# A change to a kernel

A Trainium2 kernel in raw Bass. Each change is traced through the code before it is run; then its result is given, and at the end why.

## The inputs

From the reference program:

~~~python
kernel_name = 'mk_adaln_ffn_d1_seqx_r4_d19bf0'
~~~

The reference program's inputs, by name, type and shape:

~~~text
x: float32 [128, 64, 1024]
itok_B_8_3872: int32 [128]
L0_cond_log_dt: float32 [64]
L0_cond_C: float32 [64, 64, 2]
L0_cond_log_A_real: float32 [64, 64]
L0_cond_A_imag: float32 [64, 64]
L0_cond_D: float32 [64]
L0_ffn_W_base: float32 [1024, 1024]
L0_ffn_b_base: float32 [1024]
L0_ffn_W_router: float32 [8, 1024]
L0_ffn_A: float32 [8, 16, 1024]
L0_ffn_B: float32 [8, 1024, 16]
~~~

## The kernel

This version passes the check below. Parts that the changes do not touch are left out, as marked.

~~~python
from contextlib import ExitStack
import math
import numpy as np
import concourse.bass as bass
from concourse import mybir
F32 = mybir.dt.float32
F32R = mybir.dt.float32r
I32 = mybir.dt.int32
AX_X = mybir.AxisListType.X
ALU = mybir.AluOpType
ACT = mybir.ActivationFunctionType
P = 128
BANK = 512
MAGIC = 1.5 * 2.0 ** 23
LOG2E = 1.0 / math.log(2.0)
LN2_HI = 0.693359375
LN2_LO = math.log(2.0) - LN2_HI
TWO_PI_1 = 6.28125
TWO_PI_2 = math.floor((2 * math.pi - TWO_PI_1) * 2.0 ** 20) / 2.0 ** 20
TWO_PI_3 = 2 * math.pi - TWO_PI_1 - TWO_PI_2
PI_BELOW = 3.1415925
def s4d_lora_ffn(nc, x, lengths, log_dt, C, log_A_real, A_imag, D, W_base, b_base, W_router, A_lora, B_lora, out):
    B, H, L = x.shape
    N = A_imag.shape[1]
    E, R, _ = A_lora.shape
    O = W_base.shape[0]
    ER = E * R
    NC = L // P
    HALF = NC // 2
    HC = HALF * P
# ... lines 31 to 38 left out
    UNROLL = 4
    GP = UNROLL // 2
    NPOS = P + 1
    LAM_RE, FCOL, LAM_IM = P, NPOS, 2 * NPOS
    TROW = 2 * NPOS + 2
    KROW = 2 * P
    ROUTE_STEPS, GEN_STEPS, TAB_STEPS, KSUM_STEPS = 10, 6, 6, 2
# ... lines 46 to 51 left out
    with ExitStack() as ctx:
        def sb(name, shape, dt=F32):
            return ctx.enter_context(nc.sbuf_tensor(name, shape, dt))
        def sem(name):
            return ctx.enter_context(nc.semaphore(name))
# ... lines 57 to 60 left out
        bias_rows = sb("bias_rows", [P, O])
        mask_rows = sb("mask_rows", [P, L])
        mask_cols = sb("mask_cols", [P, NC, P])
# ... lines 64 to 68 left out
        parity = sb("parity", [P, 2])
        signs = sb("signs", [P, 2, GP])
        coef = sb("coef", [P, 5, HP])
        d_rows = sb("d_rows", [2, HP])
        x_slot = sb("x_slot", [P, UNROLL, L])
# ... lines 74 to 79 left out
        tab = sb("tab", [P, UNROLL, TROW])
# ... lines 81 to 93 left out
        before = sb("before", [P, E, E])
# ... lines 95 to 101 left out
        cur = sb("cur", [P, 5, GP])
        theta = sb("theta", [P, GP, NPOS])
        turns = sb("turns", [P, GP, NPOS])
        decay = sb("decay", [P, GP, NPOS])
        sines = sb("sines", [P, GP, NPOS])
        cosines = sb("cosines", [P, GP, NPOS])
        term_a = sb("term_a", [P, GP, NPOS])
        term_b = sb("term_b", [P, GP, NPOS])
        comb = sb("comb", [P, 2, GP, TROW])
        k_full = sb("k_full", [2, GP, P])
        k_split = sb("k_split", [2, 2, GP, P], F32R)
        stage = sb("stage", [P, 4, L])
        nat = sb("nat", [N, 5, 2, N])
# ... lines 115 to 121 stand in the diff
        len_row = sb("len_row", [P, P], I32)
        len_rowf = sb("len_rowf", [P, P])
        chunk_pos = sb("chunk_pos", [P, NC])
        zeros = state[0:H, 0:2, :]
        router_stage = ym[0:E, :, :].rearrange("e c n -> e (c n)")
# ... lines 127 to 129 left out
        ps_y = [bank(f"ps_y{s}") for s in range(2)]
        ps_u = [bank(f"ps_u{s}") for s in range(2)]
        ps_h = bank("ps_h")
        k_bank = ps_h[0:2, P:P + GP * P]
        params_in = sem("params_in")
        lens_in = sem("lens_in")
        bias_in = sem("bias_in")
# ... lines 137 to 142 left out
        masks_ready = sem("masks_ready")
        pool_chain = sem("pool_chain")
        dve_chain = sem("dve_chain")
        half_angle = sem("half_angle")
        half_sin = sem("half_sin")
        nat_ready = sem("nat_ready")
        nat_turned = sem("nat_turned")
        coef_ready = sem("coef_ready")
# ... lines 151 to 157 stand in the diff
        decay_arg = sem("decay_arg")
        sincos_ready = sem("sincos_ready")
        tab_chain = sem("tab_chain")
        comb_ready = sem("comb_ready")
        tab_stored = sem("tab_stored")
        k_summed = sem("k_summed")
        ksum_chain = sem("ksum_chain")
        k_ready = sem("k_ready")
        k_stored = sem("k_stored")
        x_loaded = [sem(f"x_loaded{i}") for i in range(UNROLL)]
        tab_loaded = [sem(f"tab_loaded{i}") for i in range(UNROLL)]
# ... lines 169 to 198 left out
        NB = O // P
        blocks = [(W_base[P * i:P * (i + 1), :], P * i) for i in range(NB)]
        blocks.append((A_lora.rearrange("e r d -> (e r) d"), O))
        units = [(i, col, c0) for i, (_, col) in enumerate(blocks) for c0 in (0, HALF)]
        B_UNIT = len(units)
# ... lines 204 to 213 stand in the diff
                pe.wait_ge(stage_in[blk % 4], 16 * (blk // 4 + 1))
                for k in range(HALF):
                    mm = pe.transpose(dst[:, k * P:(k + 1) * P], stage[:, blk % 4, (c0 + k) * P:(c0 + k + 1) * P],
                                      ident[:])
            elif u < B_UNIT + 2:
                pe.wait_ge(stage_in[b_slot], 16 * (len(blocks) // 4) + 16 * E)
                for k in range(HALF):
                    c = (u - B_UNIT) * HALF + k
                    mm = pe.transpose(dst[:, k * P:(k + 1) * P], stage[:, b_slot, c * P:(c + 1) * P], ident[:])
            else:
                pe.wait_ge(router_in, 16)
                for c in range(NC):
                    mm = pe.transpose(dst[:, c * E:(c + 1) * E], router_stage[:, c * P:(c + 1) * P], ident[0:E, 0:E])
            mm.then_inc(wt_turned, 1)
        def unit_views(u):
            src = unit_bank[u % 4]
            if u < B_UNIT:
                _, col, c0 = units[u]
                return (src[:].rearrange("p (c n) -> p c n", c=HALF), w_hi[:, c0:c0 + HALF, col:col + P],
                        w_lo[:, c0:c0 + HALF, col:col + P], 1.0)
            if u < B_UNIT + 2:
                at = (u - B_UNIT) * HC
                return src[:], b2_hi[:, at:at + HC], b2_lo[:, at:at + HC], SCALING
            return (src[:, 0:NC * E].rearrange("p (c n) -> p c n", c=NC), w_hi[:, :, O + ER:COLS],
                    w_lo[:, :, O + ER:COLS], 1.0)
        def tab_source(h):
            return tab_dram[h, :, 0:TROW - 1]
        def toeplitz_source(h):
# ... lines 242 to 247 stand in the diff
        @block.sync
        def _(sp):
            def load_tab(h, j):
                sp.dma_start(tab[:, j, 0:TROW - 1], tab_source(h)).then_inc(tab_loaded[j], 16)
            def load_toep(h, j):
                sp.dma_start(toep[:, j, :, :].bitcast(F32), toeplitz_source(h)).then_inc(toep_loaded[j], 16)
            def store_tables(g):
                sp.wait_ge(comb_ready, g + 1)
                for par in range(2):
                    for half in range(2):
                        dst = bass.AP(tab_dram, (g * UNROLL + par) * (P * TROW) + half * N * TROW,
                                      [[TROW, N], [2 * P * TROW, GP], [1, TROW - 1]])
                        sp.dma_start(dst, comb[N * par:N * (par + 1), half, :, 0:TROW - 1]).then_inc(tab_stored, 16)
                sp.wait_ge(tab_stored, 64 * g + 64)
            def store_k(g):
                sp.wait_ge(k_ready, 2 * g + 2)
                for part in range(2):
                    dst = bass.AP(k_dram, (g * UNROLL) * (2 * KROW) + part * KROW + P,
                                  [[2 * KROW, 2], [4 * KROW, GP], [1, P]])
                    sp.dma_start(dst, k_split[:, part, :, :].bitcast(F32)).then_inc(k_stored, 16)
                sp.wait_ge(k_stored, 32 * g + 32)
            sp.dma_start(lin[:, 0:N], log_A_real).then_inc(params_in, 16)
            sp.dma_start(lin[:, N:N + 1], log_dt.rearrange("(h o) -> h o", o=1)).then_inc(params_in, 16)
            sp.dma_start(aim[:], A_imag).then_inc(params_in, 16)
            sp.dma_start(cc[:], C).then_inc(params_in, 16)
            sp.dma_start(len_col[:], lengths.rearrange("(b o) -> b o", o=1)).then_inc(lens_in, 16)
            sp.dma_start(len_row[:], bass.AP(lengths.tensor, 0, [[0, P], [1, B]])).then_inc(lens_in, 16)
# ... lines 275 to 284 stand in the diff
                sp.wait_ge(wt_turned, 2 * (i - 4) + 2)
                if i < len(blocks):
                    sp.dma_start(stage[:, i % 4, :], blocks[i][0]).then_inc(stage_in[i % 4], 16)
                else:
# ... lines 289 to 309 stand in the diff
                if not last or j + 3 < UNROLL:
                    load_tab(i + 3, (j + 3) % UNROLL)
                if j == 2 and not last:
                    store_k(g)
                if not last or j + 2 < UNROLL:
                    load_toep(i + 2, (j + 2) % UNROLL)
                for s in range(3):
                    sp.wait_ge(out_ready[s], i + 1)
                sp.dma_start(out[:, i, :], x_slot[:, j, :]).then_inc(stored[j], 16)
            with sp.Fori(0, H // UNROLL - 1) as t:
                for j in range(UNROLL):
                    i = UNROLL * t + j
                    head(i, j, t + 1)
                    sp.wait_ge(stored[j], 16 * t + 16)
                    sp.dma_start(x_slot[:, j, :], x[:, i + UNROLL, :]).then_inc(x_loaded[j], 16)
            for j in range(UNROLL):
                head(H - UNROLL + j, j, last=True)
            for j in range(UNROLL):
                sp.wait_ge(stored[j], 16 * (H // UNROLL))
        @block.gpsimd
        def _(pool):
            count = [0]
            def link(ins):
                count[0] += 1
                ins.then_inc(pool_chain, 1)
                pool.wait_ge(pool_chain, count[0])
# ... lines 336 to 341 left out
            pool.memset(half_pi[:], math.pi / 2).then_inc(const_ready, 1)
            iota(pos[:], [[1, NPOS]]).then_inc(const_ready, 1)
            link(pool.memset(parity[:], 0.0))
            pool.memset(signs[:, 0, :], 1.0)
            pool.memset(signs[:, 1, :], -1.0)
            iota(rank_limit[:], [[1, E]], base=3 - E).then_inc(const_ready, 1)
            link(pool.memset(lower[:], 1.0))
            pool.affine_select(out=lower[:], in_=lower[:], compare_op=ALU.is_gt, fill=0.0, base=0,
                               pattern=[[1, E], [-1, E]], channel_multiplier=0).then_inc(const_ready, 1)
            pool.wait_ge(const_ready, 5)
            link(pool.memset(parity[0:N, 0:1], 1.0))
            pool.memset(parity[N:P, 1:2], 1.0).then_inc(const_ready, 1)
            pool.wait_ge(const_ready, 6)
            pool.memset(zeros, 0.0).then_inc(zeros_ready, 1)
            iota(chunk_pos[:], [[P, NC]], channel=1)
# ... lines 357 to 407 stand in the diff
            with pool.Fori(0, H // UNROLL - 1) as t:
                for j in range(UNROLL):
                    i = UNROLL * t + j
                    if j == 0:
                        decay_argument(t + 1)
# ... lines 413 to 419 stand in the diff
        @block.scalar
        def _(act):
# ... lines 422 to 427 stand in the diff
                act.activation(decay[:], decay[:], ACT.Exp).then_inc(sincos_ready, 1)
            def group_sincos(g):
                act.wait_ge(angle_ready, 2 * g + 1)
                act.activation(sines[:], theta[:], ACT.Sin).then_inc(sincos_ready, 1)
                act.wait_ge(angle_ready, 2 * g + 2)
                act.activation(cosines[:], turns[:], ACT.Sin, scale=-1.0, bias=half_pi[:]).then_inc(sincos_ready, 1)
            def split_u(i, j):
                for half in range(2):
                    act.wait_ge(u_turned, 2 * i + half + 1)
                    c = slice(half * HALF, (half + 1) * HALF)
                    act.activation(u_hi[:, j % 2, c, :], ps_u[half][:].rearrange(chunked, c=HALF),
                                   ACT.Copy).then_inc(u_hi_ready, 1)
            def split_gf(i, j):
                act.wait_ge(g_turned, i + 1)
                act.activation(g_hi[:], ps_h[:, 0:P], ACT.Copy).then_inc(gf_hi_ready, 1)
                act.activation(f_hi[:, j % 2, :], tab[:, j % UNROLL, FCOL + 1:FCOL + NPOS],
                               ACT.Copy).then_inc(gf_hi_ready, 1)
            def copy_v(i):
                act.wait_ge(v_done, i + 1)
                act.activation(state[:, 0:HALF, :], ps_u[0][:].rearrange(chunked, c=HALF), ACT.Copy)
                act.activation(state[:, HALF:NV, :], ps_u[1][:, 0:(NV - HALF) * P].rearrange(chunked, c=NV - HALF),
                               ACT.Copy).then_inc(v_copied, 1)
            def cross_terms(i, j, c):
# ... lines 451 to 454 left out
                lam = tab[:, j % UNROLL, LAM_IM:LAM_IM + 1]
                act.activation(cross[0:N, :], state[N:P, c - 1, :], ACT.Copy, scale=lam[N:P])
                act.activation(cross[N:P, :], state[0:N, c - 1, :], ACT.Copy, scale=lam[0:N]).then_inc(cross_ready, 1)
            def split_state(i, half):
                a, b = (0, HALF - 1) if half == 0 else (HALF - 1, NV)
                act.wait_ge(state_chain, STATE_STEPS * i + 2 * (b - 1))
                act.activation(s_hi[:, a:b, :], state[:, a:b, :], ACT.Copy).then_inc(s_hi_ready, 1)
            def states(i, j, half):
                for c in ((1, 2) if half == 0 else range(3, NV)):
                    cross_terms(i, j, c)
                split_state(i, half)
            def split_y(i, half):
# ... lines 467 to 491 stand in the diff
            split_gf(1, 1)
            split_y(0, 0)
            split_y(0, 1)
            copy_v(1)
            act.wait_ge(conv_done, 2)
            split_u(2, 2)
            act.wait_ge(tab_loaded[2], 16)
            split_gf(2, 2)
            def head(i, j, t=None):
# ... lines 501 to 505 left out
                if j == 0 and t is not None:
                    group_decay(t + 1)
# ... lines 508 to 513 left out
                act.activation(hwt_hi[:], ps_h[:, 0:P], ACT.Copy).then_inc(hwt_hi_ready, 1)
# ... lines 515 to 517 left out
                if i_left(i, 3):
                    act.wait_ge(conv_done, 2 * i + 4)
                    split_u(i + 3, j + 3)
                    loads = 16 * (H // UNROLL) if t is None else 16 * t + 16 + 16 * ((j + 3) // UNROLL)
                    act.wait_ge(tab_loaded[(j + 3) % UNROLL], loads)
                    split_gf(i + 3, j + 3)
            with act.Fori(0, H // UNROLL - 1) as t:
                for j in range(UNROLL):
                    head(UNROLL * t + j, j, t)
            for i in range(H - UNROLL, H):
                head(i, i % UNROLL)
# ... lines 529 to 565 stand in the diff
                wide = [P, GP, NPOS]
                if 1 < n < 8:
                    dve.wait_ge(gen_chain, GEN_STEPS * g + n - 1)
                if n == 0:
                    if not first:
                        dve.wait_ge(comb_ready, g)
                    dve.tensor_copy(cur[:], coef[:, :, bass.ds(GP * g, GP)]).then_inc(cur_ready, 1)
                elif n == 1:
                    dve.wait_ge(cur_ready, g + 1)
                    dve.tensor_tensor(theta[:], cur[:, 1, :].unsqueeze(2).broadcast_to(wide),
                                      pos[:].unsqueeze(1).broadcast_to(wide), ALU.mult).then_inc(gen_chain, 1)
                elif n == 2:
                    dve.tensor_scalar(turns[:], theta[:], 1 / (2 * math.pi), MAGIC, ALU.mult,
                                      ALU.add).then_inc(gen_chain, 1)
                elif n == 3:
                    dve.tensor_scalar(turns[:], turns[:], -MAGIC, None, ALU.add, ALU.bypass).then_inc(gen_chain, 1)
                elif n < 7:
                    part = (TWO_PI_1, TWO_PI_2, TWO_PI_3)[n - 4]
                    dve.scalar_tensor_tensor(out=theta[:], in0=turns[:], scalar=-part, in1=theta[:], op0=ALU.mult,
                                             op1=ALU.add).then_inc(gen_chain, 1)
                elif n == 7:
                    dve.tensor_scalar(theta[:], theta[:], -PI_BELOW, PI_BELOW, ALU.max,
                                      ALU.min).then_inc(angle_ready, 1)
# ... lines 589 to 598 stand in the diff
                                      ALU.add).then_inc(ksum_chain, 1)
                elif n == 2:
                    dve.wait_ge(ksum_chain, KSUM_STEPS * g + 2)
                    dve.tensor_copy(k_split[:, 0, :, :], k_full[:]).then_inc(k_ready, 1)
                else:
                    dve.wait_ge(k_ready, 2 * g + 1)
                    dve.tensor_tensor(k_split[:, 1, :, :], k_full[:], k_split[:, 0, :, :].bitcast(F32),
                                      ALU.subtract).then_inc(k_ready, 1)
            def weight_low(u):
# ... lines 608 to 614 stand in the diff
                    c = slice(half * HALF, (half + 1) * HALF)
                    dve.tensor_tensor(u_lo[:, j % 2, c, :], ps_u[half][:].rearrange(chunked, c=HALF),
                                      u_hi[:, j % 2, c, :].bitcast(F32), ALU.subtract).then_inc(u_lo_ready, 1)
            def split_gf(i, j):
                dve.wait_ge(gf_hi_ready, 2 * i + 2)
                dve.tensor_tensor(g_lo[:], ps_h[:, 0:P], g_hi[:].bitcast(F32), ALU.subtract).then_inc(gf_lo_ready, 1)
                dve.tensor_tensor(f_lo[:, j % 2, :], tab[:, j % UNROLL, FCOL + 1:FCOL + NPOS],
                                  f_hi[:, j % 2, :].bitcast(F32), ALU.subtract).then_inc(gf_lo_ready, 1)
            def states(i, j, half, g=None):
                for c in ((1, 2) if half == 0 else range(3, NV)):
# ... lines 625 to 629 left out
                    dve.scalar_tensor_tensor(out=state[:, c, :], in0=state[:, c - 1, :],
                                             scalar=tab[:, j % UNROLL, LAM_RE:LAM_RE + 1], in1=state[:, c, :],
                                             op0=ALU.mult, op1=ALU.add).then_inc(state_chain, 1)
# ... lines 633 to 640 left out
                    dve.tensor_tensor(state[:, c, :], state[:, c, :], cross[:], ALU.add).then_inc(state_chain, 1)
                a, b = (0, HALF - 1) if half == 0 else (HALF - 1, NV)
                dve.wait_ge(s_hi_ready, 2 * i + half + 1)
                dve.tensor_tensor(s_lo[:, a:b, :], state[:, a:b, :], s_hi[:, a:b, :].bitcast(F32),
                                  ALU.subtract).then_inc(s_lo_ready, 1)
            def mask_y(i, half):
                dve.wait_ge(conv_done, 2 * i + half + 1)
                c = slice(half * HALF, (half + 1) * HALF)
                dve.tensor_tensor(ym[:, c, :], ps_y[half][:].rearrange(chunked, c=HALF),
                                  mask_cols[:, c, :], ALU.mult).then_inc(y_masked, 1)
            def split_y(i, half):
                dve.wait_ge(y_hi_ready, 2 * i + half + 1)
                c = slice(half * HALF, (half + 1) * HALF)
                dve.tensor_tensor(y_lo[:, c, :], ym[:, c, :], y_hi[:, c, :].bitcast(F32),
                                  ALU.subtract).then_inc(y_lo_ready, 1)
            def route(i):
                done = [0]
                def then(ins):
                    done[0] += 1
                    ins.then_inc(route_chain, 1)
                    dve.wait_ge(route_chain, ROUTE_STEPS * i + done[0])
# ... lines 662 to 664 left out
                dve.tensor_scalar(below[:], logit[:], top[:, 0:1], None, ALU.subtract).then_inc(below_ready, 1)
# ... lines 666 to 679 left out
            def split_hw(i):
                dve.wait_ge(hwt_hi_ready, i + 1)
                dve.tensor_tensor(hwt_lo[:], ps_h[:, 0:P], hwt_hi[:].bitcast(F32),
                                  ALU.subtract).then_inc(hwt_lo_ready, 1)
            def sum_out(i, j):
                dve.wait_ge(x_biased, i + 1)
                for s_ in range(3):
                    dve.wait_ge(lora_done, 3 * i + s_ + 1)
                    a, b = LSEG[s_], LSEG[s_ + 1]
                    dve.tensor_tensor(x_slot[:, j, a:b], ps_base[s_][:, 0:b - a], x_slot[:, j, a:b],
                                      ALU.add).then_inc(out_ready[s_], 1)
            dve.wait_ge(lens_in, 32)
            dve.tensor_copy(len_colf[:], len_col[:]).then_inc(lens_float, 1)
            dve.tensor_copy(len_rowf[:], len_row[:]).then_inc(lens_float, 1)
# ... lines 694 to 740 stand in the diff
            dve.tensor_copy(coef[0:N, :, :], turned[0:N, :, :, 0]).then_inc(coef_ready, 1)
            dve.tensor_copy(coef[N:P, :, :], turned[N:P, :, :, 1]).then_inc(coef_ready, 1)
            dve.wait_ge(coef_ready, 2)
# ... lines 744 to 759 stand in the diff
            dve.wait_ge(masks_ready, NC)
            mask_y(0, 0)
            split_y(0, 0)
            mask_y(0, 1)
            split_y(0, 1)
            split_u(2, 2)
            split_gf(2, 2)
            def head(i, j, t=None):
                g = None if t is None else t + 1
# ... lines 769 to 771 left out
                if j == 0 and t is not None:
# ... lines 773 to 792 left out
        def _(pe):
            def turn_x(i):
                pe.wait_ge(x_masked, i + 1)
                for half in range(2):
                    for k in range(HALF):
                        c = half * HALF + k
                        mm = pe.transpose(ps_u[half][:, k * P:(k + 1) * P], xm[:, c * P:(c + 1) * P], ident[:])
                    mm.then_inc(u_turned, 1)
            def turn_g(i, j, loads):
                pe.wait_ge(tab_loaded[j % UNROLL], loads)
                pe.transpose(ps_h[:, 0:P], tab[:, j % UNROLL, 0:P], ident[:]).then_inc(g_turned, 1)
# ... lines 804 to 831 left out
            def linear_start(i, first=False):
                pe.wait_ge(y_lo_ready, 2 * i + 1)
                for s in range(3):
                    if not first:
# ... lines 836 to 840 left out
            def lora(i):
                pe.wait_ge(hwt_lo_ready, i + 1)
                for s in range(3):
                    a, b = LSEG[s], LSEG[s + 1]
                    for n, (h, w) in enumerate(((hwt_hi, b2_hi), (hwt_hi, b2_lo), (hwt_lo, b2_hi))):
# ... lines 846 to 877 stand in the diff
            input_product(1, 1)
            pe.wait_ge(v_copied, 2)
            turn_x(2)
            turn_g(2, 2, 16)
            linear_start(0, first=True)
            def head(i, j, t=None):
                def loads(ahead):
                    return 16 * (H // UNROLL) if t is None else 16 * t + 16 + 16 * ((j + ahead) // UNROLL)
                linear(range(2, HALF), [0])
                if j == 2 and t is not None:
                    pe.wait_ge(gf_lo_ready, 2 * i + 6)
                    sum_k(t + 1)
                linear(range(2, HALF), [1, 2])
                pe.wait_ge(y_lo_ready, 2 * i + 2)
                linear(range(HALF, NC), [2]).then_inc(h_done, 1)
# ... lines 893 to 898 left out
                if j == 2 and t is not None:
                    pe.wait_ge(k_ready, 2 * t + 3)
# ... lines 901 to 930 left out
~~~

## The check

Each version is built for the chip and then run in the instruction-level simulator with its race detector on. The run must end, and the outputs must be finite and agree with the reference within bounds. A version can fail by a data race, a semaphore race, a deadlock, NaN or inf, wrong values, a read of memory that it has not written, or a refusal by the build. The simulator fills memory that was never written with NaN and refuses most reads of bytes that still belong to an earlier tile. The race detector takes semaphore waits and drains, with what follows from them, as order. Queue order serves between TensorE's matmuls and transposes, except in the row-tile case below; on another engine it does not order a compute instruction's write after an earlier compute instruction's read, whatever the distance. It also counts as data races, when nothing orders them, two engines on one PSUM bank and 32-partition quadrant, reads included; two matmuls from different row tiles of one tiling mode into one bank and quadrant; and two Pool instructions in which different Q7 cores both read or both write the same 16 partitions, the cores being counted from each operand's start partition. A wait on an engine's compute instruction covers its earlier compute instructions. Most reads of SBUF or PSUM bytes last written under another tensor's name are refused, padding included.

## Change 1, to the kernel above

~~~diff
--- before.py
+++ after.py
@@ -115,7 +115,7 @@
         lin = sb("lin", [H, N + 1])
         aim = sb("aim", [H, N])
         cc = sb("cc", [H, N, 2])
-        small = [sb(f"small{i}", [H, N + 1]) for i in range(9)]
+        small = [sb(f"small{i}", [H, N + 1]) for i in range(10)]
         ki = sb("ki", [H, N + 1], I32)
         len_col = sb("len_col", [P, 1], I32)
         len_colf = sb("len_colf", [P, 1])
@@ -151,7 +151,8 @@
         pad_stored = sem("pad_stored")
         wt_turned = sem("wt_turned")
         wt_hi_ready = sem("wt_hi_ready")
-        wt_lo_ready = sem("wt_lo_ready")
+        pool_low = sem("pool_low")
+        dve_low = sem("dve_low")
         cur_ready = sem("cur_ready")
         gen_chain = sem("gen_chain")
         angle_ready = sem("angle_ready")
@@ -204,10 +205,17 @@
         NUNITS = B_UNIT + 3
         b_slot = len(blocks) % 4
         unit_bank = [ps_base[0], ps_base[1], ps_base[2], ps_y[1]]
-        UNITS_1, UNITS_2 = 4, 14
+        POOL_UNITS = 11
+        U_SIN, U_NAT, U_X0, U_V0 = 4, 9, 15, 19
+        def unit_copy(u):
+            return x_slot[:, 2 + (u % 4) // 2, (u % 2) * HC:(u % 2 + 1) * HC]
         def weight_unit(pe, u):
             if u >= 4:
-                pe.wait_ge(wt_lo_ready, u - 3)
+                v = u - 4
+                if v < POOL_UNITS:
+                    pe.wait_ge(wt_hi_ready, v + 1)
+                else:
+                    pe.wait_ge(dve_low, v - POOL_UNITS + 1)
             dst = unit_bank[u % 4]
             if u < B_UNIT:
                 blk, _, c0 = units[u]
@@ -242,6 +250,33 @@
             return bass.AP(k_dram, h * (2 * KROW) + 1, [[1, P], [KROW, 2], [1, P]])
         def i_left(i, ahead):
             return not isinstance(i, int) or i + ahead < H
+        def over_pairs(q):
+            return cur[:, q, :].unsqueeze(2).broadcast_to([P, GP, NPOS])
+        def tables(engine, g, first=False):
+            done = [0]
+            def then(ins):
+                done[0] += 1
+                ins.then_inc(tab_chain, 1)
+                engine.wait_ge(tab_chain, TAB_STEPS * g + done[0])
+            if not first:
+                engine.wait_ge(tab_stored, 64 * g)
+                engine.wait_ge(k_summed, g)
+            engine.wait_ge(sincos_ready, 3 * g + 3)
+            e_re, e_im = comb[:, 0, :, 0:NPOS], comb[:, 1, :, 0:NPOS]
+            f_re, f_im = comb[:, 0, :, FCOL:FCOL + NPOS], comb[:, 1, :, FCOL:FCOL + NPOS]
+            engine.tensor_tensor(e_im, decay[:], sines[:], ALU.mult)
+            then(engine.tensor_tensor(e_re, decay[:], cosines[:], ALU.mult))
+            engine.tensor_tensor(term_a[:], e_re, over_pairs(2), ALU.mult)
+            then(engine.tensor_tensor(term_b[:], e_im, over_pairs(3), ALU.mult))
+            then(engine.tensor_tensor(f_re, term_a[:], term_b[:], ALU.subtract))
+            engine.tensor_tensor(term_a[:], e_im, over_pairs(4), ALU.mult)
+            then(engine.tensor_tensor(term_b[:], e_re, over_pairs(3), ALU.mult))
+            then(engine.tensor_tensor(f_im, term_a[:], term_b[:], ALU.subtract))
+            then(engine.tensor_tensor(comb[:, :, :, LAM_IM], comb[:, 1, :, P].unsqueeze(1).broadcast_to([P, 2, GP]),
+                                    signs[:], ALU.mult))
+            assert done[0] == TAB_STEPS
+            engine.tensor_tensor(comb[:, 1, :, LAM_RE], comb[:, 0, :, LAM_RE], signs[:, 0, :],
+                               ALU.mult).then_inc(comb_ready, 1)
         xm_reversed = bass.AP(xm, P - 1, [[L, P], [P, NC], [-1, P]])
         chunked = "p (c n) -> p c n"
         block = ctx.enter_context(nc.Block())
@@ -275,10 +310,10 @@
             for i in range(4):
                 sp.dma_start(stage[:, i, :], blocks[i][0]).then_inc(stage_in[i], 16)
             sp.dma_start(x_slot[:, 0, :], x[:, 0, :]).then_inc(x_loaded[0], 16)
+            sp.dma_start(bias_rows[:], bass.AP(b_base.tensor, 0, [[0, P], [1, O]])).then_inc(bias_in, 16)
             with nc.allow_non_contiguous_dma(reason="64 values, once"):
                 sp.dma_start(d_rows[:], D.rearrange("(g two) -> two g", two=2)).then_inc(d_in, 16)
             sp.dma_start(router_stage, W_router).then_inc(router_in, 16)
-            sp.dma_start(bias_rows[:], bass.AP(b_base.tensor, 0, [[0, P], [1, O]])).then_inc(bias_in, 16)
             sp.wait_ge(zeros_ready, 1)
             sp.dma_start(bass.AP(k_dram, 0, [[2 * KROW, H], [KROW, 2], [1, P]]), zeros).then_inc(pad_stored, 16)
             def next_block(i):
@@ -289,21 +324,21 @@
                     for e in range(E):
                         dst = stage[:, b_slot, :].rearrange("p (c e r) -> p c e r", c=NB, e=E)[:, :, e, :]
                         sp.dma_start(dst, B_lora[e].rearrange("(c p) r -> p c r", p=P)).then_inc(stage_in[b_slot], 16)
-            for i in range(4, 6):
+            for i in range(4, 8):
                 next_block(i)
+            sp.dma_start(x_slot[:, 1, :], x[:, 1, :]).then_inc(x_loaded[1], 16)
+            for i in range(8, len(blocks) + 1):
+                next_block(i)
+            sp.wait_ge(pool_low, POOL_UNITS)
+            for h in range(2, UNROLL):
+                sp.dma_start(x_slot[:, h, :], x[:, h, :]).then_inc(x_loaded[h], 16)
             store_tables(0)
-            for h in range(UNROLL - 1):
+            for h in range(1, UNROLL - 1):
                 load_tab(h, h)
-            for i in range(6, 8):
-                next_block(i)
-            for h in range(1, UNROLL):
-                sp.dma_start(x_slot[:, h, :], x[:, h, :]).then_inc(x_loaded[h], 16)
             sp.wait_ge(pad_stored, 16)
             store_k(0)
             for h in range(2):
                 load_toep(h, h)
-            for i in range(8, len(blocks) + 1):
-                next_block(i)
             def head(i, j, g=None, last=False):
                 if j == 1 and not last:
                     store_tables(g)
@@ -357,51 +392,28 @@
             link(iota(mask_rows[:], [[1, L]]))
             pool.wait_ge(lens_float, 2)
             link(pool.tensor_scalar(mask_rows[:], mask_rows[:], len_colf[:, 0:1], None, ALU.is_lt))
-            for c in range(NC):
-                ins = pool.tensor_scalar(mask_cols[:, c, :], len_rowf[:], chunk_pos[:, c:c + 1], None, ALU.is_gt)
-                ins.then_inc(masks_ready, 1)
             def mask_x(i, j, loads):
                 pool.wait_ge(x_loaded[j], loads)
                 pool.tensor_tensor(xm_reversed, x_slot[:, j, :].rearrange(chunked, c=NC),
                                    mask_rows[:].rearrange(chunked, c=NC), ALU.mult).then_inc(x_masked, 1)
                 pool.wait_ge(x_masked, i + 1)
                 pool.tensor_tensor(x_slot[:, j, :], x_slot[:, j, :], bias_rows[:], ALU.add).then_inc(x_biased, 1)
-            def over_pairs(q):
-                return cur[:, q, :].unsqueeze(2).broadcast_to([P, GP, NPOS])
             def decay_argument(g):
                 pool.wait_ge(cur_ready, g + 1)
                 pool.tensor_tensor(decay[:], over_pairs(0), pos[:].unsqueeze(1).broadcast_to([P, GP, NPOS]),
                                    ALU.mult).then_inc(decay_arg, 1)
-            def tables(g, first=False):
-                done = [0]
-                def then(ins):
-                    done[0] += 1
-                    ins.then_inc(tab_chain, 1)
-                    pool.wait_ge(tab_chain, TAB_STEPS * g + done[0])
-                if not first:
-                    pool.wait_ge(tab_stored, 64 * g)
-                    pool.wait_ge(k_summed, g)
-                pool.wait_ge(sincos_ready, 3 * g + 3)
-                e_re, e_im = comb[:, 0, :, 0:NPOS], comb[:, 1, :, 0:NPOS]
-                f_re, f_im = comb[:, 0, :, FCOL:FCOL + NPOS], comb[:, 1, :, FCOL:FCOL + NPOS]
-                pool.tensor_tensor(e_im, decay[:], sines[:], ALU.mult)
-                then(pool.tensor_tensor(e_re, decay[:], cosines[:], ALU.mult))
-                pool.tensor_tensor(term_a[:], e_re, over_pairs(2), ALU.mult)
-                then(pool.tensor_tensor(term_b[:], e_im, over_pairs(3), ALU.mult))
-                then(pool.tensor_tensor(f_re, term_a[:], term_b[:], ALU.subtract))
-                pool.tensor_tensor(term_a[:], e_im, over_pairs(4), ALU.mult)
-                then(pool.tensor_tensor(term_b[:], e_re, over_pairs(3), ALU.mult))
-                then(pool.tensor_tensor(f_im, term_a[:], term_b[:], ALU.subtract))
-                then(pool.tensor_tensor(comb[:, :, :, LAM_IM], comb[:, 1, :, P].unsqueeze(1).broadcast_to([P, 2, GP]),
-                                        signs[:], ALU.mult))
-                assert done[0] == TAB_STEPS
-                pool.tensor_tensor(comb[:, 1, :, LAM_RE], comb[:, 0, :, LAM_RE], signs[:, 0, :],
-                                   ALU.mult).then_inc(comb_ready, 1)
+            for u in range(POOL_UNITS):
+                pool.wait_ge(wt_hi_ready, u + 1)
+                _, hi, lo, _ = unit_views(u)
+                pool.tensor_tensor(lo, unit_copy(u).rearrange(chunked, c=HALF), hi.bitcast(F32),
+                                   ALU.subtract).then_inc(pool_low, 1)
             pool.wait_ge(const_ready, 6)
             decay_argument(0)
-            tables(0, first=True)
             pool.wait_ge(bias_in, 16)
             mask_x(0, 0, 16)
+            for c in range(NC):
+                ins = pool.tensor_scalar(mask_cols[:, c, :], len_rowf[:], chunk_pos[:, c:c + 1], None, ALU.is_gt)
+                ins.then_inc(masks_ready, 1)
             for h in (1, 2):
                 pool.wait_ge(u_turned, 2 * h)
                 mask_x(h, h, 16)
@@ -413,7 +425,7 @@
                     pool.wait_ge(u_turned, 2 * i + 6)
                     mask_x(i + 3, (j + 3) % UNROLL, 16 * t + 16 + 16 * ((j + 3) // UNROLL))
                     if j == 0:
-                        tables(t + 1)
+                        tables(pool, t + 1)
             i = H - UNROLL
             pool.wait_ge(u_turned, 2 * i + 6)
             mask_x(i + 3, UNROLL - 1, 16 * (H // UNROLL))
@@ -422,6 +434,10 @@
             def weight_high(u):
                 act.wait_ge(wt_turned, u + 1)
                 src, hi, _, factor = unit_views(u)
+                if u < POOL_UNITS:
+                    if u >= 4:
+                        act.wait_ge(pool_low, u - 3)
+                    act.activation(unit_copy(u).rearrange(chunked, c=HALF), src, ACT.Copy)
                 act.activation(hi, src, ACT.Copy, scale=factor).then_inc(wt_hi_ready, 1)
             def group_decay(g):
                 act.wait_ge(decay_arg, g + 1)
@@ -467,25 +483,33 @@
                 act.wait_ge(y_masked, 2 * i + half + 1)
                 c = slice(half * HALF, (half + 1) * HALF)
                 act.activation(y_hi[:, c, :], ym[:, c, :], ACT.Copy).then_inc(y_hi_ready, 1)
-            for u in range(UNITS_1):
+            for u in range(U_SIN):
                 weight_high(u)
             act.wait_ge(const_ready, 2)
             act.wait_ge(half_angle, 1)
             act.activation(small[4][:, 0:N], small[2][:, 0:N], ACT.Sin, scale=0.5).then_inc(half_sin, 1)
             act.activation(small[5][:, 0:N], small[3][:, 0:N], ACT.Sin, scale=-0.5,
                            bias=half_pi[0:H, :]).then_inc(half_sin, 1)
+            for u in range(U_SIN, U_X0 - 2):
+                weight_high(u)
+            group_decay(0)
             group_sincos(0)
-            group_decay(0)
-            for u in range(UNITS_1, UNITS_2):
+            for u in range(U_X0 - 2, U_X0):
                 weight_high(u)
             split_u(0, 0)
+            for u in range(U_X0, U_V0):
+                weight_high(u)
+            act.wait_ge(comb_ready, 1)
+            for half in range(2):
+                act.activation(tab[half * N:(half + 1) * N, 0, 0:TROW - 1], comb[0:N, half, 0, 0:TROW - 1],
+                               ACT.Copy).then_inc(tab_loaded[0], 8)
             act.wait_ge(tab_loaded[0], 16)
             split_gf(0, 0)
             act.wait_ge(pad_stored, 16)
             copy_v(0)
             states(0, 0, 0)
             states(0, 0, 1)
-            for u in range(UNITS_2, NUNITS):
+            for u in range(U_V0, NUNITS):
                 weight_high(u)
             split_u(1, 1)
             act.wait_ge(tab_loaded[1], 16)
@@ -529,37 +553,41 @@
         @block.vector
         def _(dve):
             count = [0]
+            def settle(behind):
+                if count[0] > behind:
+                    dve.wait_ge(dve_chain, count[0] - behind)
             def link(ins):
                 count[0] += 1
                 ins.then_inc(dve_chain, 1)
-                dve.wait_ge(dve_chain, count[0])
-            def ts(o, i, s1, s2, op0, op1):
+            def ts(o, i, s1, s2, op0, op1, behind=0):
+                settle(behind)
                 link(dve.tensor_scalar(o, i, s1, s2, op0, op1))
-            def tt(o, a, b, op):
+            def tt(o, a, b, op, behind=0):
+                settle(behind)
                 link(dve.tensor_tensor(o, a, b, op))
-            def stt(o, a, s, b, op0, op1):
+            def stt(o, a, s, b, op0, op1, behind=0):
+                settle(behind)
                 link(dve.scalar_tensor_tensor(out=o, in0=a, scalar=s, in1=b, op0=op0, op1=op1))
-            def exponential(v, n, e_out, em1_out, k, r, p):
-                ts(r, v, -87.0, 88.0, ALU.max, ALU.min)
-                ts(k, r, LOG2E, MAGIC, ALU.mult, ALU.add)
-                ts(k, k, -MAGIC, None, ALU.add, ALU.bypass)
-                stt(r, k, -LN2_HI, r, ALU.mult, ALU.add)
-                stt(r, k, -LN2_LO, r, ALU.mult, ALU.add)
-                ts(p, r, 1.0 / 5040, None, ALU.mult, ALU.bypass)
-                for f in (720, 120, 24, 6, 2, 1):
-                    stt(p, p, 1.0 / f, r, ALU.add, ALU.mult)
-                ts(ki[:, 0:n], k, 127.0, 2.0 ** 23, ALU.add, ALU.mult)
-                pow2 = ki[:, 0:n].bitcast(F32)
-                tt(p, p, pow2, ALU.mult)
-                if e_out is not None:
-                    tt(e_out, p, pow2, ALU.add)
-                if em1_out is not None:
-                    stt(em1_out, pow2, -1.0, p, ALU.add, ALU.add)
-            def reduce_angle(then, r, q):
-                then(dve.tensor_scalar(q, r, 1 / (2 * math.pi), MAGIC, ALU.mult, ALU.add))
-                then(dve.tensor_scalar(q, q, -MAGIC, None, ALU.add, ALU.bypass))
-                for part in (TWO_PI_1, TWO_PI_2, TWO_PI_3):
-                    then(dve.scalar_tensor_tensor(out=r, in0=q, scalar=-part, in1=r, op0=ALU.mult, op1=ALU.add))
+            EXP_STEPS = 14
+            def exp_step(n, v, width, k, r, p, behind):
+                if n == 0:
+                    ts(r, v, -87.0, 88.0, ALU.max, ALU.min, behind)
+                elif n == 1:
+                    ts(k, r, LOG2E, MAGIC, ALU.mult, ALU.add, behind)
+                elif n == 2:
+                    ts(k, k, -MAGIC, None, ALU.add, ALU.bypass, behind)
+                elif n == 3:
+                    stt(r, k, -LN2_HI, r, ALU.mult, ALU.add, behind)
+                elif n == 4:
+                    stt(r, k, -LN2_LO, r, ALU.mult, ALU.add, behind)
+                elif n == 5:
+                    ts(p, r, 1.0 / 5040, None, ALU.mult, ALU.bypass, behind)
+                elif n < 12:
+                    stt(p, p, 1.0 / math.factorial(12 - n), r, ALU.add, ALU.mult, behind)
+                elif n == 12:
+                    ts(ki[:, 0:width], k, 127.0, 2.0 ** 23, ALU.add, ALU.mult, behind)
+                else:
+                    tt(p, p, ki[:, 0:width].bitcast(F32), ALU.mult, behind)
             def magnitude(dst, src):
                 return dve.scalar_tensor_tensor(out=dst, in0=src, scalar=-1.0, in1=src, op0=ALU.mult, op1=ALU.max)
             def angle_step(g, n, first=False):
@@ -589,10 +617,10 @@
                 else:
                     dve.wait_ge(angle_ready, 2 * g + 1)
                     magnitude(turns[:], theta[:]).then_inc(angle_ready, 1)
-            def k_step(g, n):
+            def k_step(g, n, sums=k_bank):
                 if n == 0:
                     dve.wait_ge(k_summed, g + 1)
-                    dve.tensor_copy(k_full[:], k_bank.rearrange(chunked, c=GP)).then_inc(ksum_chain, 1)
+                    dve.tensor_copy(k_full[:], sums.rearrange(chunked, c=GP)).then_inc(ksum_chain, 1)
                 elif n == 1:
                     dve.wait_ge(ksum_chain, KSUM_STEPS * g + 1)
                     dve.tensor_tensor(k_full[:, :, 0], k_full[:, :, 0], d_rows[:, bass.ds(GP * g, GP)],
@@ -608,7 +636,7 @@
                 dve.wait_ge(wt_hi_ready, u + 1)
                 src, hi, lo, factor = unit_views(u)
                 dve.scalar_tensor_tensor(out=lo, in0=src, scalar=factor, in1=hi.bitcast(F32),
-                                         op0=ALU.mult, op1=ALU.subtract).then_inc(wt_lo_ready, 1)
+                                         op0=ALU.mult, op1=ALU.subtract).then_inc(dve_low, 1)
             def split_u(i, j):
                 for half in range(2):
                     dve.wait_ge(u_hi_ready, 2 * i + half + 1)
@@ -694,47 +722,68 @@
             dve.wait_ge(params_in, 64)
             s = [v[:, 0:N] for v in small]
             ex = small[6]
-            exponential(lin[:], N + 1, ex[:], None, small[0][:], small[1][:], small[7][:])
+            for n in range(EXP_STEPS):
+                exp_step(n, lin[:], N + 1, small[0][:], small[1][:], small[7][:], 0)
+            tt(ex[:], small[7][:], ki[:].bitcast(F32), ALU.add)
             mag, dt = ex[:, 0:N], ex[:, N:N + 1]
             a_nat, w_nat = nat[:, 0, 0, :], nat[:, 1, 0, :]
-            ts(a_nat, mag, dt, -1.0, ALU.mult, ALU.mult)
-            ts(w_nat, aim[:], dt, None, ALU.mult, ALU.bypass)
-            ts(s[2], w_nat, 1.0, None, ALU.mult, ALU.bypass)
-            reduce_angle(link, s[2], s[3])
-            ts(s[2], s[2], -PI_BELOW, PI_BELOW, ALU.max, ALU.min)
-            magnitude(s[3], s[2]).then_inc(half_angle, 1)
-            exponential(a_nat, N, None, s[8], s[0], s[1], s[7])
+            angle, quot, inv, em1 = s[2], s[3], s[9], s[8]
+            settle(0)
+            ts(angle, aim[:], dt, None, ALU.mult, ALU.bypass, 1)
+            ts(a_nat, mag, dt, -1.0, ALU.mult, ALU.mult, 1)
+            ts(w_nat, aim[:], dt, None, ALU.mult, ALU.bypass, 1)
+            for n in range(EXP_STEPS):
+                exp_step(n, a_nat, N, s[0], s[1], s[7], 1 if n < 13 else 0)
+                if n == 0:
+                    ts(quot, angle, 1 / (2 * math.pi), MAGIC, ALU.mult, ALU.add, 1)
+                elif n == 1:
+                    ts(quot, quot, -MAGIC, None, ALU.add, ALU.bypass, 1)
+                elif n < 5:
+                    stt(angle, quot, -(TWO_PI_1, TWO_PI_2, TWO_PI_3)[n - 2], angle, ALU.mult, ALU.add, 1)
+                elif n == 5:
+                    ts(angle, angle, -PI_BELOW, PI_BELOW, ALU.max, ALU.min, 1)
+                elif n == 6:
+                    settle(1)
+                    magnitude(quot, angle).then_inc(half_angle, 1)
+                    dve.wait_ge(half_angle, 1)
+                elif n == 7:
+                    tt(inv, mag, mag, ALU.mult, 1)
+                elif n == 8:
+                    tt(em1, aim[:], aim[:], ALU.mult, 1)
+                elif n == 9:
+                    tt(inv, inv, em1, ALU.add, 0)
+                elif n == 10:
+                    settle(1)
+                    link(dve.reciprocal(inv, inv))
+            stt(em1, ki[:, 0:N].bitcast(F32), -1.0, s[7], ALU.add, ALU.add, 0)
             dve.wait_ge(half_sin, 2)
-            sn, cs, em1 = s[4], s[5], s[8]
-            tt(s[0], sn, sn, ALU.mult)
-            ts(s[0], s[0], -2.0, None, ALU.mult, ALU.bypass)
-            stt(s[1], s[0], 1.0, em1, ALU.add, ALU.mult)
-            tt(s[1], s[1], s[0], ALU.add)
-            tt(s[2], sn, cs, ALU.mult)
-            stt(s[2], em1, 1.0, s[2], ALU.add, ALU.mult)
-            ts(s[2], s[2], 2.0, None, ALU.mult, ALU.bypass)
+            sn, cs = s[4], s[5]
             c_re, c_im = cc[:, :, 0], cc[:, :, 1]
-            tt(s[3], c_re, s[1], ALU.mult)
-            tt(s[4], c_im, s[2], ALU.mult)
-            tt(s[3], s[3], s[4], ALU.subtract)
-            tt(s[4], c_re, s[2], ALU.mult)
-            tt(s[5], c_im, s[1], ALU.mult)
-            tt(s[4], s[4], s[5], ALU.add)
-            tt(s[0], mag, mag, ALU.mult)
-            tt(s[1], aim[:], aim[:], ALU.mult)
-            tt(s[0], s[0], s[1], ALU.add)
-            link(dve.reciprocal(s[0], s[0]))
-            tt(s[1], s[4], aim[:], ALU.mult)
-            tt(s[2], s[3], mag, ALU.mult)
-            tt(s[1], s[1], s[2], ALU.subtract)
-            tt(s[2], s[3], aim[:], ALU.mult)
-            tt(s[5], s[4], mag, ALU.mult)
-            stt(s[2], s[2], -1.0, s[5], ALU.mult, ALU.subtract)
-            stt(nat[:, 2, 0, :], s[1], 2.0, s[0], ALU.mult, ALU.mult)
-            stt(nat[:, 3, 0, :], s[2], 2.0, s[0], ALU.mult, ALU.mult)
-            stt(nat[:, 4, 0, :], s[1], -2.0, s[0], ALU.mult, ALU.mult)
+            tt(s[0], sn, sn, ALU.mult, 1)
+            tt(s[2], sn, cs, ALU.mult, 1)
+            ts(s[0], s[0], -2.0, None, ALU.mult, ALU.bypass, 1)
+            stt(s[2], em1, 1.0, s[2], ALU.add, ALU.mult, 1)
+            stt(s[1], s[0], 1.0, em1, ALU.add, ALU.mult, 1)
+            ts(s[2], s[2], 2.0, None, ALU.mult, ALU.bypass, 1)
+            tt(s[1], s[1], s[0], ALU.add, 1)
+            tt(s[4], c_im, s[2], ALU.mult, 1)
+            tt(s[3], c_re, s[1], ALU.mult, 1)
+            tt(s[7], c_re, s[2], ALU.mult, 1)
+            tt(s[5], c_im, s[1], ALU.mult, 1)
+            tt(s[3], s[3], s[4], ALU.subtract, 1)
+            tt(s[7], s[7], s[5], ALU.add, 1)
+            tt(s[2], s[3], mag, ALU.mult, 1)
+            tt(s[1], s[7], aim[:], ALU.mult, 1)
+            tt(s[4], s[3], aim[:], ALU.mult, 1)
+            tt(s[5], s[7], mag, ALU.mult, 1)
+            tt(s[1], s[1], s[2], ALU.subtract, 1)
+            stt(s[4], s[4], -1.0, s[5], ALU.mult, ALU.subtract, 1)
+            stt(nat[:, 2, 0, :], s[1], 2.0, inv, ALU.mult, ALU.mult, 1)
+            stt(nat[:, 3, 0, :], s[4], 2.0, inv, ALU.mult, ALU.mult, 1)
+            stt(nat[:, 4, 0, :], s[1], -2.0, inv, ALU.mult, ALU.mult, 1)
+            settle(0)
             dve.tensor_copy(nat[:, :, 1, :], nat[:, :, 0, :]).then_inc(nat_ready, 1)
-            for u in range(UNITS_1):
+            for u in range(POOL_UNITS, POOL_UNITS + 2):
                 weight_low(u)
             dve.wait_ge(nat_turned, 1)
             turned = ps_h[:, 0:5 * H].rearrange("p (k h two) -> p k h two", k=5, two=2)
@@ -744,16 +793,19 @@
             dve.wait_ge(const_ready, 6)
             for n in range(ANGLE_STEPS):
                 angle_step(0, n, first=True)
-            for u in range(UNITS_1, UNITS_2):
+            tables(dve, 0, first=True)
+            for u in range(POOL_UNITS + 2, U_X0):
                 weight_low(u)
+            split_u(0, 0)
             dve.wait_ge(d_in, 16)
             for n in range(K_STEPS):
-                k_step(0, n)
-            split_u(0, 0)
+                k_step(0, n, ps_y[0][0:2, 0:GP * P])
             split_gf(0, 0)
+            for u in range(U_X0, U_V0):
+                weight_low(u)
             states(0, 0, 0)
             states(0, 0, 1)
-            for u in range(UNITS_2, NUNITS):
+            for u in range(U_V0, NUNITS):
                 weight_low(u)
             split_u(1, 1)
             split_gf(1, 1)
@@ -846,32 +898,35 @@
                         mm = pe.matmul(ps_base[s][:, 0:b - a], h[:], w[:, a:b], start=False, stop=(n == 2),
                                        skip_group_check=True)
                     mm.then_inc(lora_done, 1)
-            def sum_k(g):
+            def sum_k(g, sums=k_bank):
                 pe.wait_ge(comb_ready, g + 1)
-                pe.matmul(k_bank, parity[:], comb[:, 0, :, FCOL:FCOL + P], start=True,
+                pe.matmul(sums, parity[:], comb[:, 0, :, FCOL:FCOL + P], start=True,
                           stop=True).then_inc(k_summed, 1)
             pe.wait_ge(const_ready, 1)
-            for u in range(UNITS_1):
+            for u in range(U_NAT):
                 weight_unit(pe, u)
             pe.wait_ge(nat_ready, 1)
             for k in range(5):
                 mm = pe.transpose(ps_h[:, k * H:(k + 1) * H], nat[:, k, :, :].rearrange("h two n -> h (two n)"),
                                   ident[0:H, 0:H])
             mm.then_inc(nat_turned, 1)
-            for u in range(UNITS_1, UNITS_2):
+            for u in range(U_NAT, U_X0):
+                weight_unit(pe, u)
+            turn_x(0)
+            for u in range(U_X0, U_V0):
                 weight_unit(pe, u)
             pe.wait_ge(const_ready, 6)
-            sum_k(0)
-            turn_x(0)
-            pe.wait_ge(k_ready, 1)
+            sum_k(0, ps_y[0][0:2, 0:GP * P])
             turn_g(0, 0, 16)
             input_product(0, 0)
-            for u in range(UNITS_2, NUNITS):
+            for u in range(U_V0, NUNITS):
                 weight_unit(pe, u)
-            pe.wait_ge(wt_lo_ready, NUNITS)
             pe.wait_ge(v_copied, 1)
             turn_x(1)
             turn_g(1, 1, 16)
+            pe.wait_ge(k_ready, 2)
+            pe.wait_ge(pool_low, POOL_UNITS)
+            pe.wait_ge(dve_low, NUNITS - POOL_UNITS)
             pe.wait_ge(toep_loaded[0], 16)
             conv(0, 0, 0)
             conv(0, 0, 1)
~~~

### Trace

1. Hunks in order.
- `small` grows from 9 to 10 tensors.
- `wt_lo_ready` becomes `pool_low` and `dve_low`.
- `weight_unit` has new bank-free waits, and `unit_copy` stages units in x_slot slots 2 and 3.
- `tables` becomes engine-generic.
- SP is reordered: bias earlier, x slot 1 alone, slots 2 and 3 after `pool_low`, and `load_tab` only for 1 and 2.
- Pool: mask_cols moves later, 11 low parts are added, group 0 tables go.
- ACT copies units to x_slot, is reordered, and fills tab slot 0 itself with two increments of 8.
- DVE: waits go before instructions with `behind`, setup is interleaved, `tables(dve, 0)` and `k_step` on ps_y[0].
- PE: new unit splits, `sum_k(0)` to ps_y[0], k_ready 2 before conv.

2. Sizes. `src.rearrange(c=HALF)` over a bank of 512 suggests HC = 512, NC = 8, L = 1024. `x_slot` receives O columns, so NB = 8, blocks = 9, B_UNIT = 18, NUNITS = 21. U_V0 = 19 and POOL_UNITS = 11 fit.

3. Does unit_copy alias live data? u%4 = 0,1 gives slot 2 halves 0 and 1; 2,3 gives slot 3. For u=4 ACT waits `pool_low` 1, so Pool has read unit 0. For u=10 it waits 7. SP loads slots 2 and 3 only after `pool_low` 11, and Pool's reads followed ACT's writes. x0 and x1 use other slots. Factor is 1.0 for every u < 11, so the Pool subtraction needs no scale. Pool touches only SBUF.

4. Bank reuse. Unit 4 waits `wt_hi_ready` 1. The copy activation precedes the hi activation, so one wait covers both PSUM reads. Unit 14 waits 11. Unit 15 (v=11) waits `dve_low` 1, which is weight_low(11), the last reader of bank 3. Unit 20 waits 6, weight_low(16). The final wait is 10 = 21 - 11, and DVE issues 11,12 / 13,14 / 15..18 / 19,20, which is 10. Closed.

5. Deadlock, early part. PE runs units 0..8; unit 8 needs `wt_hi_ready` 5. ACT runs 0..3, then waits `half_angle`. DVE reaches that from params alone, then needs `half_sin` 2, which ACT gives. ACT continues 4..12; PE passes nat_ready and runs 9..14. DVE's lows 11 and 12 need `wt_hi_ready` 13, which ACT gives before group_decay(0). Pool's 11 lows need hi 11, also before it. Pool then waits cur_ready 1, DVE's angle step 0 after coef. ACT gets decay_arg and angle_ready, so sincos reaches 3.

6. Deadlock, later part. DVE does tables and comb_ready 1, then lows 13 and 14. ACT highs 13 and 14 need PE units that precede turn_x(0). turn_x(0) needs x_masked 1, which Pool gives after decay_argument. PE unit 17 needs `dve_low` 3 and 18 needs 4; both come before DVE blocks in split_u(0,0), which needs only turn_x and ACT. PE then does sum_k and turn_g. turn_g needs ACT's tab copy, after highs 15..18, all turned already. DVE k_step needs k_summed 1, already issued. Units 19 and 20 need low 15 and 16, which DVE issues after split_gf(0,0). SP waits wt_turned 12 for block 9, then pool_low, then comb_ready 1: all reached. No cycle.

7. `behind=1` leaves exactly the immediately previous linked instruction open. The exp loop pairs:
- after w_nat, exp 0 reads a_nat, two back and so complete;
- quot reads angle while r is open;
- k reads r while quot is open;
- then k/quot, r/angle, r/angle, p/clamp alternate without touching each other's outputs.

n=6: magnitude is not counted. Does n=7 then read p with n=6 open, since settle(1) skips it? `dve.wait_ge(half_angle, 1)` is on a later DVE instruction and covers p.

n=7,8: inv and em1 are written between p steps. n=9 ends with `tt(inv, inv, em1, ALU.add, 0)`. n=10's reciprocal follows p, so inv is complete. n=11 reads p, two back. n=12 writes ki from k, with p open. n=13 uses 0, and so does em1.

8. The tail, by neighbour pairs: em1|s0, s0|s2, s2|s0, s0|s2 (reads em1 and s2), s2|s1 (reads s0), s1|s2, s2|s1, s1|s4 (reads s2), s4|s3 (reads s1), s3|s7, s7|s5, s5|s3 (reads s4), s3|s7 (reads s5), s7|s2 (reads s3), s2|s1 (reads s7), s1|s4, s4|s5, s5|s1 (reads s2), s1|s4 (reads s5), s4|nat2 (reads s1), nat2|nat3 (reads s4), nat3|nat4. No read uses the open output. Is any overwritten tensor being read by its predecessor? s4 as sn was last read several back; s2 before `s3*mag` was read by s7's first product, long complete. None. `settle(0)` precedes the nat copy.

9. Values: factorials 6..1 for n = 6..11 equal 720..1. The angle is aim*dt as before. s7 carries the old s[4], s4 the old s[2]; signs agree. em1 overwrites aim² only after inv used it.

10. `tables(dve, 0)`: each dependent pair is separated by `then`. Signs are covered by const_ready 6. Pool's tables(1) waits tab_stored 64, behind comb_ready 1, so tab_chain's first 6 increments precede Pool's. cur for group 1 is written after comb_ready 1, and decay_argument(1) waits cur_ready 2, after DVE's reads of decay.

11. Tab slot 0: store_tables puts comb[0:N, half, 0] at head 0, rows half*N. ACT writes the same to tab[half*N:...]. The width TROW-1 = 259 stops at LAM_IM = 258, all written. ACT's read of comb precedes its sincos 6, which Pool waits on before overwriting.

`then_inc(tab_loaded[0], 8)` twice: only both give 16, so PE and ACT's wait is sound. The next SP load of slot 0 reaches 32, as readers expect. Is a compute increment of 8 legal? The Trainium skill (Key Constraints) gives compute increments as 1, and its DMA rules ask that a DMA semaphore be 0 at first DMA use; here the first DMA finds 16. Neither names a refusal by the build or a wrong count in the simulator. This stays open as a risk.

12. PSUM of sum_k(0): ps_y[0] is no unit bank. DVE reads it after k_summed; conv(0,0,0) follows PE's wait for k_ready 2. ps_h: turn_g(0) follows comb_ready 1, which is after DVE's coef reads, so the removed k_ready wait is not missed there.

13. mask_cols moved: mask_y waits masks_ready NC; chunk_pos is covered by later Pool links. Growth in SBUF is 260 bytes a partition; the total cannot be formed.

14. Weighing: waits, counts and bank reuse all close. The riskiest new access is ACT's write of tab slot 0, closed by `act.wait_ge(comb_ready, 1)` and the full 16, with a residual doubt on the increment of 8. The forecast is a pass.

Verdict before the run: it passes the check (chance of passing: 82 in 100).

### Result

The version passed the check.

## Why change 1 passed

A near version failed with a data race:

~~~text
RaceCondition: Single-core race (core 0)
READ(ki) without proper synchronization with prior op WRITE(ki) which is DVE instruction #44, but this READ is only synchronized with DVE instructions through #43.
Prior Instruction I-1161 : DVE TensorScalarPtr wait:S[dve_chain]>=39 out=[dt.int32@ki_set:[[65, 64], [1, 64]]] in=[dt.float32@small0_set:[[65, 64], [1, 64]], 127, 8388608] op0=AluOpType.add reverse0=False op1=AluOpType.mult reverse1=False apply_transpose=False is_tensor_scalar_addr=False is_scalar_tensor_tensor=False is_tensor_tensor_scan=False negate_second_output=False  update:S[dve_chain]++1
[cut]
~~~

From that version to this one:

~~~diff
--- before.py
+++ after.py
@@ -734,5 +734,5 @@
             ts(w_nat, aim[:], dt, None, ALU.mult, ALU.bypass, 1)
             for n in range(EXP_STEPS):
-                exp_step(n, a_nat, N, s[0], s[1], s[7], 1)
+                exp_step(n, a_nat, N, s[0], s[1], s[7], 1 if n < 13 else 0)
                 if n == 0:
                     ts(quot, angle, 1 / (2 * math.pi), MAGIC, ALU.mult, ALU.add, 1)
@@ -756,5 +756,5 @@
                     settle(1)
                     link(dve.reciprocal(inv, inv))
-            stt(em1, ki[:, 0:N].bitcast(F32), -1.0, s[7], ALU.add, ALU.add)
+            stt(em1, ki[:, 0:N].bitcast(F32), -1.0, s[7], ALU.add, ALU.add, 0)
             dve.wait_ge(half_sin, 2)
             sn, cs = s[4], s[5]
~~~

The place easiest to break is the end of the interleaved exponential. Up to `n == 11` each step is followed or preceded by an unrelated one, so `behind=1`, which leaves the latest linked instruction open, is safe. The exception is `n == 7`: `magnitude` is not linked, and `dve.wait_ge(half_angle, 1)` covers the read of `p` there. At `n == 12` no branch adds a filler. `ts(ki[:, 0:width], k, ...)` is followed at once by `tt(p, p, ki[:, 0:width].bitcast(F32), ...)`. The line `exp_step(n, a_nat, N, s[0], s[1], s[7], 1 if n < 13 else 0)` makes that read wait for the whole chain.

The near version passed 1 throughout. By count, the `ki` write is linked instruction 41, and its own wait is 39, as printed. The read then waited for 40 only. Two length copies and `magnitude` stand outside the chain count, giving DVE #44 for the write and #43 for what was covered, as the message says. The rule, that DVE queue order does not make a same-engine read-after-write safe, comes from the message and the Trainium skill's VectorE page.

The explicit 0 on the `em1` line changes nothing, since `stt` defaults to `behind=0`. The tail keeps one unrelated instruction between each writer and reader.

The trace in hindsight. Step 7 decided it: it found `n=13 uses 0` right after the `ki` write, and step 8's pairs recount correctly. Step 7's own list of pairs skips the one of `n == 2`, `k` and `angle`, which touches no open output either. Step 5 has one false remark: "DVE reaches that from params alone". `dve.wait_ge(lens_in, 32)` stands first; both semaphores are fed by SP loads near the start, so the no-deadlock conclusion stands. The bank waits of step 4 and the `dve_low` total of 10 recount right. Step 2's sizes (HC 512, NB 8, 21 units) were inferred, and steps 3 to 6 rest on them. The result settles step 11's doubt for the build and simulator: two ACT increments of 8 on `tab_loaded[0]` are accepted. It also settles step 13's open space total. How the chip treats the increment of 8: not run.

To carry over. When waits on a VectorE chain are relaxed to leave the latest instruction open, list each adjacent pair of linked instructions, especially where the interleaved filler runs out, and check that the second does not read the first's output and does not overwrite what the first reads or writes.
